# A change to a kernel

A Trainium2 kernel in Tile for eight cores. Each change is traced through the code before it is run; then its result is given, and at the end why.

## The inputs

From the reference program:

~~~python
kernel_name = 'mk_perceiver_d1_seqx_r2_0ef1a9'
~~~

The reference program's inputs, by name, type and shape, before any split over the cores:

~~~text
x: bfloat16 [1, 512, 512]
ctx_1024: bfloat16 [1, 8192, 512]
L0_xattn_Wq: bfloat16 [512, 512]
L0_xattn_bq: bfloat16 [512]
L0_xattn_Wk: bfloat16 [512, 512]
L0_xattn_bk: bfloat16 [512]
L0_xattn_Wv: bfloat16 [512, 512]
L0_xattn_bv: bfloat16 [512]
L0_xattn_We: bfloat16 [512, 512]
L0_xattn_be: bfloat16 [512]
L0_attn_W_qkva: bfloat16 [1536, 512]
L0_attn_gamma: bfloat16 [512]
L0_ffn_gate_w: bfloat16 [16, 512]
L0_ffn_w1: bfloat16 [16, 512, 512]
L0_ffn_w2: bfloat16 [16, 512, 512]
L0_ffn_shared_gu: bfloat16 [1024, 512]
L0_ffn_shared_down: bfloat16 [512, 512]
~~~

## The kernel

This version passes the check below.

~~~python
import concourse.bass as bass
import concourse.tile as tile
from concourse import mybir
BF = mybir.dt.bfloat16
F32 = mybir.dt.float32
I32 = mybir.dt.int32
ACT = mybir.ActivationFunctionType
ALU = mybir.AluOpType
AX = mybir.AxisListType
GROUPS = [list(range(8))]
SCALE = 1.0 / (32.0 ** 0.5)
LN_EPS = 1e-5
BIG = 1e26
MAGIC = float(0x5F3759DF)
TINY = LN_EPS * 1e-24 / 512.0
def input_shard_spec():
    every = ("core_a", "core_b", "hbm")
    return {
        "ctx_1024": (None, every, None),
        "L0_ffn_w1": (every, None, None),
        "L0_ffn_w2": (every, None, None),
    }
def kernel(tc, ins, outs):
    nc = tc.nc
    out = outs[0]
    pid = nc.partition_id()
    with tc.sbuf_pool(name="sb", bufs=1) as sb, \
            tc.psum_pool(name="ps", bufs=1, reuse_waits="tile") as psp, \
            tc.sbuf_pool(name="pp", bufs=6) as pp, \
            tc.manual_schedule():
        kept = {}
        def T(shape, dt, name):
            key = (name, *shape)
            if key not in kept:
                kept[key] = sb.tile(shape, dt, name=name)
            return kept[key]
        names = [0]
        def bank(b, shape=(128, 512)):
            names[0] += 1
            return psp.tile(list(shape), F32, name=f"b{names[0]}", offset=b * 2048)
        ring = [7]
        turn = [0]
        def ps_tile():
            turn[0] += 1
            return bank(ring[turn[0] % len(ring)])
        x = ins["x"][0]
        ctx = ins["ctx_1024"][0]
        xt = [T([128, 2, 512], BF, f"xt{c}") for c in range(2)]
        ctxT = [T([128, 4, 512], BF, f"ctxT{h}") for h in range(2)]
        wq = T([128, 4, 512], BF, "wq")
        wk = T([128, 4, 512], BF, "wk")
        wv = T([128, 4, 512], BF, "wv")
        we = T([128, 4, 512], BF, "we")
        w1T = [T([128, 4, 512], BF, f"w1T{e}") for e in range(2)]
        w2T = [T([128, 4, 512], BF, f"w2T{e}") for e in range(2)]
        wqg = T([128, 4, 1536], BF, "wqkvaT")
        guT = T([128, 4, 1024], BF, "guT")
        dnT = T([128, 4, 512], BF, "dnT")
        gwT = T([128, 4, 16], BF, "gwT")
        def wslice(key, lo, hi):
            return ins[key][:, lo:hi].rearrange("(k p) e -> p k e", p=128)
        def xload(c):
            nc.sync.dma_start(out=xt[c][:], in_=x[c * 256:(c + 1) * 256, :].rearrange("(q p) d -> p q d", p=128))
        xload(0)
        xload(1)
        nc.scalar.dma_start(out=wk[:, :, 0:128], in_=wslice("L0_xattn_Wk", 0, 128))
        nc.sync.dma_start_transpose(out=ctxT[0][:], in_=ctx[0:512, :])
        nc.scalar.dma_start(out=wv[:, :, 0:128], in_=wslice("L0_xattn_Wv", 0, 128))
        nc.scalar.preload_act_table_set("natural_log_exp_and_others")
        nc.sync.dma_start(out=wq[:, :, 0:128], in_=wslice("L0_xattn_Wq", 0, 128))
        nc.sync.dma_start_transpose(out=ctxT[1][:], in_=ctx[512:1024, :])
        for w, key in ((wq, "L0_xattn_Wq"), (wk, "L0_xattn_Wk"), (wv, "L0_xattn_Wv")):
            nc.sync.dma_start(out=w[:, :, 128:512], in_=wslice(key, 128, 512))
        nc.sync.dma_start(out=we[:], in_=wslice("L0_xattn_We", 0, 512))
        nc.sync.dma_start_transpose(out=wqg[:], in_=ins["L0_attn_W_qkva"][:, :])
        nc.sync.dma_start_transpose(out=gwT[:], in_=ins["L0_ffn_gate_w"][:, :])
        nc.sync.dma_start_transpose(out=guT[:], in_=ins["L0_ffn_shared_gu"][:, :])
        for e in range(2):
            nc.sync.dma_start_transpose(out=w1T[e][:], in_=ins["L0_ffn_w1"][e])
        nc.sync.dma_start_transpose(out=dnT[:], in_=ins["L0_ffn_shared_down"][:, :])
        for e in range(2):
            nc.sync.dma_start_transpose(out=w2T[e][:], in_=ins["L0_ffn_w2"][e])
        identb = T([128, 128], BF, "identb")
        nc.gpsimd.memset(identb[:], 1.0)
        nc.gpsimd.affine_select(out=identb[:], in_=identb[:], pattern=[[-1, 128]], compare_op=ALU.is_equal,
                                fill=0.0, base=0, channel_multiplier=1)
        braw = T([20, 128], BF, "braw")
        for i, key in enumerate(("L0_xattn_bk", "L0_xattn_bq", "L0_xattn_be", "L0_attn_gamma", "L0_xattn_bv")):
            nc.gpsimd.dma_start(out=braw[4 * i:4 * i + 4, :], in_=ins[key][:].rearrange("(k p) -> k p", p=128))
        bcol = T([128, 20], F32, "bcol")
        bk, bq, be, gam = (bcol[:, 4 * i:4 * i + 4] for i in range(4))
        bvh = T([128, 4], BF, "bvh")
        be2 = T([128, 4], F32, "be2")
        ones = T([128, 128], BF, "ones")
        nc.vector.memset(ones[:], 1.0 / 512.0)
        kT = T([128, 4, 1024], BF, "kT")
        qT = [T([128, 4, 256], BF, f"qT{c}") for c in range(2)]
        vaug = T([128, 8, 16, 33], BF, "vaug")
        nc.vector.memset(vaug[:, :, :, 32:33], 1.0)
        carry = [T([128, 4, 17], F32, f"carry{c}") for c in range(2)]
        nc.vector.memset(carry[0][:], 0.0)
        sel2 = T([128, 2, 32], BF, "sel2")
        nc.gpsimd.memset(sel2[:], 0.0)
        sel = sel2[:, 0, 0:16]
        own = T([128, 16], BF, "own")
        nc.gpsimd.tensor_copy(own[:], identb[:, bass.ds(pid * 16, 16)])
        def make_sel():
            self32 = T([128, 16], F32, "self32")
            nc.vector.tensor_reduce(out=self32[:], in_=identb[:].rearrange("p (r a) -> p a r", a=16), axis=AX.X, op=ALU.add)
            nc.vector.tensor_copy(sel, self32[:])
            nc.vector.tensor_copy(sel2[:, 1, 16:32], self32[:])
        epsb = T([128, 1], F32, "epsb")
        nc.vector.memset(epsb[:], LN_EPS)
        def warm(n, t):
            for i in range(n):
                nc.tensor.matmul(t[:, 0:128], lhsT=ones[:], rhs=ones[:], start=True, stop=True)
        def bc(ap, n=4):
            return ap.unsqueeze(1).to_broadcast([128, n, ap.shape[-1]])
        def rsqrt(out_, v, n, tag, eng=nc.vector):
            t = T([128, n], F32, "nr" + tag)
            eng.tensor_scalar(out=out_.bitcast(I32), in0=v.bitcast(I32), scalar1=-0.5, scalar2=MAGIC,
                              op0=ALU.mult, op1=ALU.add)
            for _ in range(2):
                eng.tensor_tensor(out=t[:], in0=out_, in1=out_, op=ALU.mult)
                if eng is nc.vector:
                    eng.scalar_tensor_tensor(out=t[:], in0=t[:], scalar=-0.5, in1=v, op0=ALU.mult, op1=ALU.mult)
                    eng.scalar_tensor_tensor(out=out_, in0=t[:], scalar=1.5, in1=out_, op0=ALU.add, op1=ALU.mult)
                else:
                    eng.tensor_tensor(out=t[:], in0=t[:], in1=v, op=ALU.mult)
                    eng.tensor_scalar(out=t[:], in0=t[:], scalar1=-0.5, scalar2=1.5, op0=ALU.mult, op1=ALU.add)
                    eng.tensor_tensor(out=out_, in0=out_, in1=t[:], op=ALU.mult)
        def biases(t):
            nc.tensor.matmul(t[:, 0:20], lhsT=braw[:], rhs=identb[0:20, 0:20], start=True, stop=True)
            nc.vector.tensor_copy(bcol[:], t[:, 0:20])
            nc.vector.tensor_copy(bvh[:], bcol[:, 16:20])
        xn0 = [T([128, 2, 512], BF, f"xn0_{c}") for c in range(2)]
        xc = [T([128, 4, 256], BF, f"xc{c}") for c in range(2)]
        mv = [T([128, 2, 2], F32, f"mv{c}") for c in range(2)]
        rstd = [T([128, 2], F32, f"rstd{c}") for c in range(2)]
        def x_stats(c, q):
            st = T([128, 2, 6], F32, f"bn{c}")
            nc.vector.bn_stats(out=st[:, q, :], in_=xt[c][:, q, :])
            nc.vector.bn_aggr(out=mv[c][:, q, :], in_=st[:, q, :])
        def x_rstd(c):
            nc.scalar.activation(rstd[c][:], mv[c][:, :, 1], ACT.Ln, bias=epsb[:])
            nc.scalar.activation(rstd[c][:], rstd[c][:], ACT.Exp, scale=-0.5)
        def x_norm(c):
            for q in range(2):
                nc.vector.tensor_scalar(out=xn0[c][:, q, :], in0=xt[c][:, q, :], scalar1=mv[c][:, q, 0:1],
                                        scalar2=rstd[c][:, q:q + 1], op0=ALU.subtract, op1=ALU.mult)
        def x_turn(c, half, t, eng="dve"):
            for i in range(2):
                m = 2 * half + i
                for q in range(2):
                    nc.tensor.matmul(t[:, i * 256 + q * 128:i * 256 + (q + 1) * 128], lhsT=xn0[c][:, q, m * 128:(m + 1) * 128],
                                     rhs=identb[:], start=(i == 0 and q == 0), stop=(i == 1 and q == 1))
            dst = xc[c][:, 2 * half:2 * half + 2, :].rearrange("p m t -> p (m t)")
            if eng == "act":
                nc.scalar.activation(dst, t, ACT.Identity)
            else:
                nc.vector.tensor_copy(dst, t)
        def q_proj(pairs, t):
            for i, (c, g) in enumerate(pairs):
                for k in range(4):
                    nc.tensor.matmul(t[:, i * 256:(i + 1) * 256], lhsT=wq[:, k, g * 128:(g + 1) * 128], rhs=xc[c][:, k, :],
                                     start=(i == 0 and k == 0), stop=(i == len(pairs) - 1 and k == 3))
            for i, (c, g) in enumerate(pairs):
                nc.vector.tensor_scalar(out=qT[c][:, g, :], in0=t[:, i * 256:(i + 1) * 256], scalar1=bq[:, g:g + 1], scalar2=None,
                                        op0=ALU.add)
        def k_proj(g, h, t, eng="dve"):
            for k in range(4):
                nc.tensor.matmul(t, lhsT=wk[:, k, g * 128:(g + 1) * 128], rhs=ctxT[h][:, k, :], start=(k == 0), stop=(k == 3))
            dst = kT[:, g, h * 512:(h + 1) * 512]
            if eng == "act":
                nc.scalar.activation(dst, t, ACT.Identity, bias=bk[:, g:g + 1])
            else:
                nc.vector.tensor_scalar(out=dst, in0=t, scalar1=bk[:, g:g + 1], scalar2=None, op0=ALU.add)
        def v_proj(g, h, t):
            for i in range(4):
                for k in range(4):
                    nc.tensor.matmul(t[:, i * 128:(i + 1) * 128], lhsT=ctxT[h][:, k, i * 128:(i + 1) * 128],
                                     rhs=wv[:, k, g * 128:(g + 1) * 128], start=(i == 0 and k == 0), stop=(i == 3 and k == 3))
            nc.vector.tensor_copy(vaug[:, 4 * h:4 * h + 4, 4 * g:4 * g + 4, 0:32],
                                  t.rearrange("p (i h e) -> p i h e", i=4, h=4))
        r1 = [[T([128, 2, 2, 128], BF, f"r1_{c}_{g}") for g in range(4)] for c in range(2)]
        r2 = [T([128, 8, 16], F32, f"r2_{c}") for c in range(2)]
        r3 = [T([128, 8, 4, 32], BF, f"r3_{c}") for c in range(2)]
        rw = [T([128, 2, 16], F32, f"rw_{c}") for c in range(2)]
        r4 = [[T([128, 512], BF, f"r4_{c}_{q}") for q in range(2)] for c in range(2)]
        r5 = [[T([128, 512], BF, f"r5_{c}_{q}") for q in range(2)] for c in range(2)]
        every = [t for c in range(2) for t in (*r1[c], r2[c], r3[c], rw[c], *r4[c], *r5[c])]
        def scores(i, c, g, ktp, safe=False):
            ts = [bank(2 * ((2 * i + pr) % 3), (128, 2, 2, 256)) for pr in range(2)]
            for kt in range(2):
                for pr in range(2):
                    for hh in range(2):
                        j = 2 * pr + hh
                        ko = (2 * ktp + kt) * 128
                        nc.tensor.matmul(ts[pr][:, hh, kt, :], lhsT=kT[32 * j:32 * j + 32, g, ko:ko + 128],
                                         rhs=qT[c][32 * j:32 * j + 32, g, :], start=not safe or kt == 0, stop=not safe)
            if safe:
                for j in range(4):
                    for kt in range(2):
                        nc.tensor.matmul(ts[j // 2][:, j % 2, kt, :], lhsT=pick[32 * j:32 * j + 32, 4 * g + j, :],
                                         rhs=mT[c][32 * j:32 * j + 32, :],
                                         start=False, stop=kt == 1)
            ps = []
            for pr in range(2):
                p = pp.tile([128, 2, 2, 256], BF, name="P")
                nc.scalar.activation(p[:], ts[pr][:], ACT.Exp, scale=SCALE)
                ps.append(p)
            return ps
        def av(g, ktp, pr, p, acc):
            for kt in range(2):
                for hh in range(2):
                    j = 2 * pr + hh
                    for qc in range(2):
                        first = ktp == 0 and pr == 0 and kt == 0 and hh == 0 and qc == 0
                        last = ktp == 3 and pr == 1 and kt == 1 and hh == 1 and qc == 1
                        nc.tensor.matmul(acc[:, qc, j, :], lhsT=p[:, hh, kt, qc * 128:(qc + 1) * 128],
                                         rhs=vaug[:, 2 * ktp + kt, 4 * g + j, :], start=first, stop=last)
        def finish_group(c, g, acc, cc, sems):
            ob = T([128, 2, 2, 128], BF, f"ob{c}_{g}")
            nc.vector.tensor_copy(ob[:, :, 0, :].rearrange("p q (h e) -> p q h e", e=32), acc[:, :, :, 0:32])
            dst = ob[:, :, 1, :].rearrange("p q (h e) -> p q h e", e=32)
            if (c, g) == (1, 3):
                nc.scalar.activation(dst, acc[:, :, :, 32:33].to_broadcast([128, 2, 4, 32]), ACT.Identity)
            else:
                sb4 = T([128, 2, 4, 1], BF, f"sb4_{c}_{g}")
                nc.vector.tensor_copy(sb4[:], acc[:, :, :, 32:33])
                nc.gpsimd.tensor_copy(dst, sb4[:].to_broadcast([128, 2, 4, 32]))
            inc = cc.remote_dma_broadcast_einops(
                r1[c][g][:].rearrange("p q v e -> p (q v e)"), ob[:].rearrange("p q v e -> p (q v e)"),
                remote_sem=sems[g], rearrange="R (S a) f -> S (R a) f")
            cc.wait_inc(sems[g], inc, acquire=[r1[c][g][:]])
        an = [T([128, 4, 32], BF, f"an{c}") for c in range(2)]
        u = [T([128, 4, 32], F32, f"u{c}") for c in range(2)]
        def merge(c, gs):
            n = len(gs)
            po = ps_tile()
            for i, g in enumerate(gs):
                r = r1[c][g]
                for v in range(2):
                    for q in range(2):
                        o = (v * n + i) * 32 + 16 * q
                        nc.tensor.matmul(po[:, o:o + 16], lhsT=r[:, q, v, :], rhs=sel,
                                         start=(i == 0 and q == 0 and v == 0), stop=(i == n - 1 and q == 1 and v == 1))
            w = n * 32
            rs = T([128, w], F32, f"rS{c}_{gs[0]}")
            sl = slice(gs[0], gs[-1] + 1)
            nc.vector.reciprocal(rs[:], po[:, w:2 * w])
            nc.vector.tensor_tensor(out=an[c][:, sl, :].rearrange("p g t -> p (g t)"), in0=po[:, 0:w], in1=rs[:], op=ALU.mult)
            nc.vector.tensor_tensor(out=u[c][:, sl, :].rearrange("p g t -> p (g t)"), in0=po[:, w:2 * w], in1=rs[:], op=ALU.max)
        xb = [T([128, 4, 2, 16], F32, f"xb{c}") for c in range(2)]
        xbc = [T([128, 4, 32], F32, f"xbc{c}") for c in range(2)]
        xbh = T([128, 4, 2, 32], BF, "xbh")
        wem = T([128, 4, 128], BF, "wem")
        def own_x(t):
            for m in range(4):
                for k in range(4):
                    nc.tensor.matmul(t[:, 256 + m:257 + m], lhsT=we[:, k, m * 128:(m + 1) * 128], rhs=bvh[:, k:k + 1],
                                     start=(m == 0 and k == 0), stop=False)
            for c in range(2):
                for m in range(4):
                    for q in range(2):
                        o = ((c * 4 + m) * 2 + q) * 16
                        nc.tensor.matmul(t[:, o:o + 16], lhsT=xt[c][:, q, m * 128:(m + 1) * 128], rhs=own[:],
                                         start=False, stop=(o == 240))
            nc.vector.tensor_tensor(out=be2[:], in0=t[:, 256:260], in1=be, op=ALU.add)
            for c in range(2):
                nc.vector.tensor_tensor(out=xb[c][:].rearrange("p m q a -> p m (q a)"),
                                        in0=t[:, c * 128:(c + 1) * 128].rearrange("p (m s) -> p m s", m=4),
                                        in1=be2[:].unsqueeze(2).to_broadcast([128, 4, 32]), op=ALU.add)
                nc.vector.tensor_copy(xbh[:, :, c, :], xb[c][:].rearrange("p m q a -> p m (q a)"))
        def centre_x(t):
            for m in range(4):
                nc.tensor.matmul(t[:, 0:64], lhsT=ones[:], rhs=xbh[:, m].rearrange("p c t -> p (c t)"), start=(m == 0), stop=(m == 3))
            for c in range(2):
                nc.vector.tensor_tensor(out=xbc[c][:], in0=xb[c][:].rearrange("p m q a -> p m (q a)"),
                                        in1=bc(t[:, c * 32:(c + 1) * 32]), op=ALU.subtract)
        def we_mean(g):
            s = T([128, 1], F32, f"wes{g}")
            nc.vector.tensor_reduce(out=s[:], in_=we[:, g, :], axis=AX.X, op=ALU.add)
            nc.vector.tensor_scalar(out=wem[:, g, :], in0=s[:].to_broadcast([128, 128]), scalar1=-1.0 / 512.0, scalar2=None,
                                    op0=ALU.mult)
        eps2 = {}
        for tag, val in (("a", TINY * 2.0 ** 42), ("f", LN_EPS)):
            eps2[tag] = T([128, 1], F32, "eps2" + tag)
            nc.vector.memset(eps2[tag][:], val)
        ln21 = T([128, 1], F32, "ln21")
        nc.vector.memset(ln21[:], 21.0 * 0.6931471805599453)
        def silu2(h, hid, n):
            t = pp.tile([128, 512], F32, name="s")
            nc.scalar.activation(t[:, 0:n], h, ACT.Tanh, scale=0.5)
            nc.vector.scalar_tensor_tensor(out=hid, in0=t[:, 0:n], scalar=1.0, in1=h, op0=ALU.add, op1=ALU.mult)
        def out_proj(c, gs, xp, first, last):
            for g in gs:
                for m in range(4):
                    wm = we[:, g, m * 128:(m + 1) * 128]
                    a = an[c][:, g, :]
                    nc.tensor.matmul(xp[:, m * 32:(m + 1) * 32], lhsT=wm, rhs=a, start=(first and g == gs[0] and m == 0), stop=False)
                    nc.tensor.matmul(xp[:, m * 32:(m + 1) * 32], lhsT=wem[:, g, :], rhs=a, start=False, stop=(last and m == 3 and g == gs[-1]))
        def out_plain(c, xq):
            for g in range(4):
                for m in range(4):
                    nc.tensor.matmul(xq[:, m * 32:(m + 1) * 32], lhsT=we[:, g, m * 128:(m + 1) * 128], rhs=an[c][:, g, :],
                                     start=(g == 0 and m == 0), stop=(g == 3 and m == 3))
        X = [{}, {}]
        def v3(ap):
            return ap.rearrange("p (m t) -> p m t", m=4)
        def inv_std(c, tag, st):
            rs = T([128, 32], F32, f"rs{tag}{c}")
            if c == 0:
                v = T([128, 32], F32, f"v{tag}{c}")
                nc.vector.tensor_scalar(out=v[:], in0=st[:, 0:32], scalar1=0.0 if tag == "a" else LN_EPS, scalar2=TINY,
                                        op0=ALU.add, op1=ALU.max)
                rsqrt(rs[:], v[:], 32, f"{tag}{c}")
            else:
                up = 2.0 ** 42 if tag == "a" else 1.0
                nc.scalar.activation(rs[:], st[:, 0:32], ACT.Ln, scale=up, bias=eps2[tag][:])
                nc.scalar.activation(rs[:], rs[:], ACT.Exp, scale=-0.5, bias=ln21[:] if tag == "a" else 0.0)
                nc.scalar.preload_act_table_set("exp_and_others")
            return rs
        def square_mean(c, tag, d):
            sq = T([128, 4, 32], BF, f"sq{tag}{c}")
            nc.vector.tensor_tensor(out=sq[:], in0=d[:], in1=d[:], op=ALU.mult)
            X[c]["sq" + tag] = sq
        def mean_mm(src):
            st = ps_tile()
            for m in range(4):
                nc.tensor.matmul(st[:, 0:32], lhsT=ones[:], rhs=src[:, m], start=(m == 0), stop=(m == 3))
            return st
        def s1_first(c, gs):
            X[c]["xp"] = ps_tile()
            out_proj(c, gs, X[c]["xp"], True, gs[-1] == 3)
        def s1_last(c):
            d = X[c]["d"] = T([128, 4, 32], F32, f"d{c}")
            nc.vector.tensor_tensor(out=d[:], in0=v3(X[c]["xp"][:, 0:128]), in1=xbc[c][:], op=ALU.add)
            square_mean(c, "a", d)
        def s2(c):
            d = X[c]["d"]
            st = mean_mm(X[c]["sqa"])
            rs = inv_std(c, "a", st)
            xn = X[c]["xn"] = T([128, 4, 32], BF, f"xn{c}")
            nc.vector.scalar_tensor_tensor(out=xn[:], in0=bc(rs[:]), scalar=TINY ** -0.5, in1=d[:], op0=ALU.min, op1=ALU.mult)
        def s2_x1(c):
            x1 = X[c]["x1"] = T([128, 4, 32], F32, f"x1_{c}")
            xq = ps_tile()
            out_plain(c, xq)
            nc.vector.tensor_tensor(out=x1[:], in0=v3(xq[:, 0:128]), in1=xb[c][:].rearrange("p m q a -> p m (q a)"), op=ALU.add)
        def s3(c, cc, sems):
            xn, x1 = X[c]["xn"], X[c]["x1"]
            if len(ring) > 2:
                ha, hv, hq = (ps_tile()[:, 0:128] for _ in range(3))
            else:
                hp = ps_tile()
                ha, hv, hq = (hp[:, i * 128:(i + 1) * 128] for i in range(3))
            for j, (h, e0) in enumerate(((ha, 8), (hv, 4), (hq, 0))):
                for i in range(4):
                    for k in range(4):
                        lone = len(ring) > 2
                        nc.tensor.matmul(h[:, i * 32:(i + 1) * 32], lhsT=wqg[:, k, (e0 + i) * 128:(e0 + i + 1) * 128], rhs=xn[:, k, :],
                                         start=(i == 0 and k == 0 and (lone or j == 0)),
                                         stop=(i == 3 and k == 3 and (lone or j == 2)))
            tz = T([128, 4, 2, 16], F32, f"tz{c}")
            a, a0 = az[c], a0z[c]
            ypl = T([128, 2, 128], F32, f"ypl{c}")
            pl, yl = ypl[:, 0, :], ypl[:, 1, :]
            nc.scalar.activation(tz[:].rearrange("p m q t -> p (m q t)"), ha, ACT.Tanh, scale=0.5)
            tv = tz[:].rearrange("p m q t -> p (m q) t")
            nc.vector.tensor_scalar(out=a[:, :, 1:16], in0=tv[:, :, 1:16], scalar1=0.5, scalar2=0.5, op0=ALU.mult, op1=ALU.add)
            nc.vector.tensor_scalar(out=a0[:, :, 0:1], in0=tv[:, :, 0:1], scalar1=0.5, scalar2=0.5, op0=ALU.mult, op1=ALU.add)
            a2 = a[:].rearrange("p s t -> p (s t)")
            nc.vector.tensor_tensor_scan(out=yl, data0=a2, data1=hv,
                                         initial=0.0, op0=ALU.mult, op1=ALU.add)
            nc.vector.tensor_tensor_scan(out=pl, data0=a2, data1=a0[:].rearrange("p s t -> p (s t)"),
                                         initial=0.0, op0=ALU.mult, op1=ALU.add)
            cy = T([128, 16], F32, f"cy{c}")
            nc.vector.tensor_copy(cy[:], ypl[:].rearrange("p v (s t) -> p (v s) t", t=16)[:, :, 15])
            inc = cc.remote_dma_broadcast_einops(r2[c][:], cy[:], remote_sem=sems[4], repeat="R p f -> S p R f")
            cc.wait_inc(sems[4], inc, acquire=[r2[c][:]])
            nc.vector.tensor_tensor(out=yl, in0=yl, in1=hq, op=ALU.mult)
            nc.vector.tensor_tensor(out=pl, in0=pl, in1=hq, op=ALU.mult)
            nc.vector.tensor_tensor(out=yl, in0=yl, in1=x1[:].rearrange("p m t -> p (m t)"), op=ALU.add)
            X[c]["pl"], X[c]["yl"] = pl, yl
            if c == 1:
                nc.vector.tensor_copy(yaz[1][:, :, 0], carry[0][:, :, 16])
        def s4(c):
            pa, ya = paz[c], yaz[c]
            rr = r2[c][:].rearrange("p r (v m q) -> p v m q r", v=2, m=4, q=2)
            nc.vector.tensor_copy(pa[:, :, 1:17].rearrange("p m (q r) -> p m q r", q=2), rr[:, 0])
            nc.vector.tensor_copy(ya[:, :, 1:17].rearrange("p m (q r) -> p m q r", q=2), rr[:, 1])
            nc.vector.tensor_tensor_scan(out=carry[c][:].rearrange("p m s -> p (m s)"),
                                         data0=pa[:].rearrange("p m s -> p (m s)"),
                                         data1=ya[:].rearrange("p m s -> p (m s)"),
                                         initial=0.0, op0=ALU.mult, op1=ALU.add)
            x2 = X[c]["x2"] = T([128, 4, 32], F32, f"x2_{c}")
            mine = carry[c][:, :, 0:16].rearrange("p m (q r) -> p m q r", q=2)[:, :, :, bass.ds(pid, 1)]
            nc.vector.tensor_tensor(out=x2[:].rearrange("p m (q t) -> p m q t", q=2),
                                    in0=X[c]["pl"].rearrange("p (m q t) -> p m q t", m=4, q=2),
                                    in1=mine.to_broadcast([128, 4, 2, 16]), op=ALU.mult)
            yl = v3(X[c]["yl"])
            x2h = X[c]["x2h"] = T([128, 4, 32], BF, f"x2h{c}")
            nc.vector.tensor_tensor(out=x2h[:], in0=x2[:], in1=yl, op=ALU.add)
            nc.vector.tensor_tensor(out=x2[:], in0=x2[:], in1=yl, op=ALU.add)
        def s5(c):
            x2 = X[c]["x2"]
            mt = mean_mm(X[c]["x2h"])
            d3 = X[c]["d3"] = T([128, 4, 32], F32, f"d{c}")
            nc.vector.tensor_tensor(out=d3[:], in0=x2[:], in1=bc(mt[:, 0:32]), op=ALU.subtract)
            square_mean(c, "f", d3)
            x2l = X[c]["x2l"] = T([128, 4, 32], BF, f"x2l{c}")
            nc.gpsimd.tensor_tensor(out=x2l[:], in0=x2[:], in1=X[c]["x2h"][:], op=ALU.subtract)
        def s6(c, cc, sems, between=lambda: None):
            d3 = X[c]["d3"]
            st = mean_mm(X[c]["sqf"])
            between()
            rs = inv_std(c, "f", st)
            xf = X[c]["xf"] = T([128, 4, 32], F32, f"xf{c}")
            xh = X[c]["xh"] = T([128, 4, 32], BF, f"xh{c}")
            nc.vector.tensor_tensor(out=xh[:], in0=d3[:], in1=bc(rs[:]), op=ALU.mult)
            inc = cc.remote_dma_broadcast_einops(r3[c][:].rearrange("p r m t -> p r (m t)"), xh[:].rearrange("p m t -> p (m t)"),
                                                 remote_sem=sems[5], repeat="R p f -> S p R f")
            cc.wait_inc(sems[5], inc, acquire=[r3[c][:]])
            nc.vector.tensor_tensor(out=xf[:], in0=d3[:], in1=bc(rs[:]), op=ALU.mult)
        def s7_router(c):
            xf = X[c]["xf"]
            lg = ps_tile()
            for k in range(4):
                nc.tensor.matmul(lg[0:32, 0:16], lhsT=xf[:, k, :], rhs=gwf[:, k, :], start=(k == 0), stop=(k == 3))
            t8 = T([32, 8], F32, f"t8{c}")
            lgs = T([32, 16], F32, f"lgs{c}")
            nc.vector.tensor_copy(lgs[:], lg[0:32, 0:16])
            nc.vector.max(out=t8[:], in_=lgs[:])
            nm = T([32, 1], F32, f"nm{c}")
            nc.vector.tensor_scalar(out=nm[:], in0=t8[:, 0:1], scalar1=-1.0, scalar2=None, op0=ALU.mult)
            ex = T([32, 16], F32, f"ex{c}")
            nc.scalar.activation(ex[:], lgs[:], ACT.Exp, bias=nm[:])
            X[c]["router"] = lgs, t8, ex
        def s7_weights(c, cc, sems):
            lgs, t8, ex = X[c]["router"]
            wt = T([32, 16], F32, f"wt{c}")
            ws = T([32, 1], F32, f"ws{c}")
            nc.vector.scalar_tensor_tensor(out=wt[:], in0=lgs[:], scalar=t8[:, 3:4], in1=ex[:], op0=ALU.is_ge, op1=ALU.mult)
            nc.vector.tensor_reduce(out=ws[:], in_=wt[:], axis=AX.X, op=ALU.add)
            nc.vector.reciprocal(ws[:], ws[:])
            nc.vector.tensor_scalar(out=wt[:], in0=wt[:], scalar1=ws[:, 0:1], scalar2=0.5, op0=ALU.mult, op1=ALU.mult)
            inc = cc.remote_dma_broadcast_einops(rw[c][:], wt[:], remote_sem=sems[6], repeat="R (q a) f -> S (R a) q f",
                                                 sizes={"a": 16})
            cc.wait_inc(sems[6], inc, acquire=[rw[c][:]])
        def s7_shared(c):
            xh = X[c]["xh"]
            gp = ps_tile()
            for i in range(8):
                for k in range(4):
                    nc.tensor.matmul(gp[:, i * 32:(i + 1) * 32], lhsT=guT[:, k, i * 128:(i + 1) * 128], rhs=xh[:, k, :],
                                     start=(i == 0 and k == 0), stop=(i == 7 and k == 3))
            sg = T([128, 128], F32, f"sg{c}")
            sh = X[c]["sh"] = T([128, 4, 32], BF, f"sh{c}")
            silu2(gp[:, 0:128], sg[:], 128)
            nc.vector.scalar_tensor_tensor(out=sh[:].rearrange("p m t -> p (m t)"), in0=sg[:], scalar=0.5, in1=gp[:, 128:256],
                                           op0=ALU.mult, op1=ALU.mult)
        def s8(c, n):
            e, i2 = divmod(n, 2)
            if n == 0:
                X[c]["hid"] = T([128, 2, 4, 256], BF, f"hid{c}")
            h = ps_tile()
            for i in range(2):
                for k in range(4):
                    io = (2 * i2 + i) * 128
                    nc.tensor.matmul(h[:, i * 256:(i + 1) * 256], lhsT=w1T[e][:, k, io:io + 128],
                                     rhs=r3[c][:, :, k, :].rearrange("p r (q a) -> p q r a", a=16),
                                     start=(i == 0 and k == 0), stop=(i == 1 and k == 3))
            t = pp.tile([128, 512], F32, name="s")
            nc.scalar.activation(t[:], h[:], ACT.Tanh, scale=0.5)
            X[c]["h", n] = t, h
        def s8_hid(c, n):
            e, i2 = divmod(n, 2)
            t, h = X[c]["h", n]
            nc.vector.scalar_tensor_tensor(out=X[c]["hid"][:, e, 2 * i2:2 * i2 + 2].rearrange("p i t -> p (i t)"), in0=t[:],
                                           scalar=1.0, in1=h[:], op0=ALU.add, op1=ALU.mult)
        def s9(c, q, e):
            if "wmy" not in X[c]:
                wmy = X[c]["wmy"] = T([128, 2, 2], F32, f"wmy{c}")
                nc.vector.tensor_copy(wmy[:], rw[c][:, :, bass.ds(pid * 2, 2)])
            wmy, hid = X[c]["wmy"], X[c]["hid"]
            o = X[c]["o", q, e] = ps_tile()
            for i in range(4):
                nc.tensor.matmul(o[:], lhsT=hid[:, e, i, 128 * q:128 * q + 128], rhs=w2T[e][:, i, :],
                                 start=(i == 0), stop=(i == 3))
            if e == 0:
                o0 = X[c]["o0", q] = pp.tile([128, 512], F32, name="s")
                nc.scalar.activation(o0[:], o[:], ACT.Identity, scale=wmy[:, q, 0:1])
        def s9_send(c, q, cc, sems):
            pt = T([128, 512], BF, f"pt{c}_{q}")
            nc.vector.scalar_tensor_tensor(out=pt[:], in0=X[c]["o", q, 1][:], scalar=X[c]["wmy"][:, q, 1:2],
                                           in1=X[c]["o0", q][:], op0=ALU.mult, op1=ALU.add)
            inc = cc.remote_dma_broadcast_einops(r4[c][q][:], pt[:], remote_sem=sems[7 + q], rearrange="R (S a) f -> S (R a) f")
            cc.wait_inc(sems[7 + q], inc, acquire=[r4[c][q][:]])
        def s10(c):
            fp = ps_tile()
            for i in range(4):
                nc.tensor.matmul(fp[0:32, :], lhsT=X[c]["sh"][:, i, :], rhs=dnT[:, i, :], start=(i == 0), stop=False)
            for m in range(4):
                for part in ("x2h", "x2l"):
                    nc.tensor.matmul(fp[0:32, m * 128:(m + 1) * 128], lhsT=X[c][part][:, m, :], rhs=identb[:],
                                     start=False, stop=(m == 3 and part == "x2l"))
            res = X[c]["res"] = T([32, 512], F32, f"res{c}")
            nc.scalar.activation(res[:], fp[0:32, :], ACT.Identity)
        def s11(c, q, cc, sems):
            fp = ps_tile()
            fo = T([32, 512], BF, f"fo{c}_{q}")
            nc.tensor.matmul(fp[0:32, :], lhsT=sel2[:, q, :], rhs=r4[c][q][:], start=True, stop=True)
            nc.vector.tensor_tensor(out=fo[:], in0=fp[0:32, :], in1=X[c]["res"][:], op=ALU.add)
            inc = cc.remote_dma_broadcast_einops(r5[c][q][:], fo[16 * q:16 * q + 16, :], remote_sem=sems[9 + q], repeat="R a f -> S (R a) f")
            cc.wait_inc(sems[9 + q], inc, acquire=[r5[c][q][:]])
            nc.sync.dma_start(out=out[0, c * 256 + q * 128:c * 256 + (q + 1) * 128, :], in_=r5[c][q][:])
        okb = [T([128, 128], BF, f"ok{c}") for c in range(2)]
        cnt = T([128, 1], F32, "cnt")
        rc = T([128, 8], F32, "rc")
        flag = T([128, 1], I32, "flag")
        def guard(c):
            nc.gpsimd.tensor_scalar(out=okb[c][:], in0=u[c][:].rearrange("p g t -> p (g t)"), scalar1=BIG, scalar2=None,
                                    op0=ALU.is_le)
        def guard_send(cc, sem):
            t = ps_tile()
            for c in range(2):
                nc.tensor.matmul(t[:, 0:128], lhsT=ones[:], rhs=okb[c][:], start=c == 0, stop=c == 1)
            junk = T([128, 128], F32, "junk")
            nc.scalar.activation(junk[:], t[:, 0:128], ACT.Identity, accum_out=cnt[:])
            inc = cc.remote_dma_broadcast_einops(rc[:].unsqueeze(2), cnt[:], remote_sem=sem, repeat="R p f -> S p R f")
            cc.wait_inc(sem, inc, acquire=[rc[:]])
        def guard_read():
            n = 8
            while n > 1:
                n //= 2
                nc.gpsimd.tensor_tensor(out=rc[:, 0:n], in0=rc[:, 0:n], in1=rc[:, n:2 * n], op=ALU.add)
            nc.gpsimd.tensor_scalar(out=flag[:], in0=rc[:, 0:1], scalar1=511.9, scalar2=None, op0=ALU.is_lt)
        def row_max(cc, sem):
            mx = T([128, 4, 16], F32, "mx")
            gm = T([128, 64], F32, "gm")
            m2 = T([128, 2], F32, "m2")
            hl = T([128, 4, 4, 2, 16], BF, "hl")
            for cq in range(4):
                c, qc = divmod(cq, 2)
                for hd in range(16):
                    g, j = divmod(hd, 4)
                    for h in range(2):
                        t = ps_tile()
                        nc.tensor.matmul(t[:], lhsT=qT[c][32 * j:32 * j + 32, g, qc * 128:(qc + 1) * 128],
                                         rhs=kT[32 * j:32 * j + 32, g, h * 512:(h + 1) * 512], start=True, stop=True)
                        nc.vector.tensor_reduce(out=m2[:, h:h + 1], in_=t[:], axis=AX.X, op=ALU.max)
                    nc.vector.tensor_tensor(out=mx[:, cq, hd:hd + 1], in0=m2[:, 0:1], in1=m2[:, 1:2], op=ALU.max)
            inc = cc.remote_dma_broadcast_einops(rm[:], mx[:].rearrange("p c h -> p (c h)"), remote_sem=sem,
                                                 repeat="R p f -> S p R f")
            cc.wait_inc(sem, inc, acquire=[rm[:]])
            nc.vector.tensor_reduce(out=gm[:], in_=rm[:].rearrange("p r f -> p f r"), axis=AX.X, op=ALU.max)
            g3 = gm[:].rearrange("p (c h) -> p c h", c=4)
            for j in range(4):
                nc.vector.tensor_copy(hl[:, :, j, 0, :], g3)
                nc.vector.tensor_tensor(out=hl[:, :, j, 1, :], in0=g3, in1=hl[:, :, j, 0, :], op=ALU.subtract)
            for cq in range(4):
                c, qc = divmod(cq, 2)
                t = ps_tile()
                nc.tensor.matmul(t[:, 0:128], lhsT=hl[:, cq].rearrange("p j v h -> p (j v h)"), rhs=identb[:], start=True, stop=True)
                nc.vector.tensor_copy(mT[c][:, qc * 128:(qc + 1) * 128], t[:, 0:128])
            nc.vector.tensor_scalar(out=pick, in0=sel.unsqueeze(2).to_broadcast([128, 16, 128]), scalar1=-1.0, scalar2=None,
                                    op0=ALU.mult)
        rm = T([128, 8, 64], F32, "rm")
        mT = [T([128, 256], BF, f"mT{c}") for c in range(2)]
        pick = wq[:].rearrange("p k (h e) -> p (k h) e", e=128)
        gwf = T([128, 4, 16], F32, "gwf")
        az, a0z, paz, yaz = ([T(sh, F32, f"{n}{c}") for c in range(2)] for n, sh in
                             (("az", [128, 8, 16]), ("a0z", [128, 8, 16]), ("paz", [128, 4, 17]), ("yaz", [128, 4, 17])))
        for t in (*az, *a0z, *paz, *yaz):
            nc.gpsimd.memset(t[:], 0.0)
        extras = []
        done = set()
        extras = []
        done = {("q", 0, 0), ("k", 0, 0), *(("q", 1, g) for g in range(1, 4))}
        def ex(key, fn, *args):
            extras.append((key, lambda: fn(*args, ps_tile()[:])))
        def pop():
            key, fn = extras.pop(0)
            fn()
            done.add(key)
        def need(*key):
            while key not in done:
                pop()
        ex(("v", 0, 0), v_proj, 0, 0)
        ex(("k", 0, 1), k_proj, 0, 1)
        ex(("v", 0, 1), v_proj, 0, 1)
        ex(("q", 1, 0), q_proj, [(1, 0)])
        for g in range(1, 4):
            ex(("q", 0, g), q_proj, [(0, g), (1, g)])
            for h in range(2):
                ex(("k", g, h), k_proj, g, h)
                ex(("v", g, h), v_proj, g, h)
        ex(("own",), own_x)
        ex(("centre",), centre_x)
        order = [(0, 0), (1, 0), (0, 1), (1, 1), (0, 2), (0, 3), (1, 2), (1, 3)]
        steps = [(c, g, ktp) for c, g in order for ktp in range(4)]
        wt_ = bank(6)
        x_stats(0, 0)
        x_stats(0, 1)
        x_rstd(0)
        x_stats(1, 0)
        x_norm(0)
        x_stats(1, 1)
        warm(55, wt_)
        x_turn(0, 0, bank(0)[:])
        x_turn(0, 1, bank(1)[:], eng="act")
        x_rstd(1)
        biases(bank(2))
        k_proj(0, 0, bank(4)[:], eng="act")
        x_norm(1)
        q_proj([(0, 0)], bank(3))
        x_turn(1, 0, bank(5)[:])
        x_turn(1, 1, bank(4)[:])
        for k in range(4):
            nc.gpsimd.tensor_scalar(out=wqg[:, k, :], in0=wqg[:, k, :], scalar1=gam[:, k:k + 1], scalar2=None, op0=ALU.mult)
        nc.gpsimd.tensor_copy(gwf[:], gwT[:])
        with tc.collective(replica_groups=GROUPS, shared_outs=[t[:] for t in (rc, *every)], sems=23) as cc:
            sems = [cc.sems[0:11], cc.sems[11:22]]
            P = {}
            acc = {}
            def do_av(i, pr):
                c, g, ktp = steps[i]
                need("v", g, ktp // 2)
                if (c, g) not in acc:
                    acc[c, g] = bank(6, (128, 2, 4, 33))
                av(g, ktp, pr, P[i][pr], acc[c, g])
                if ktp == 3 and pr == 1:
                    finish_group(c, g, acc[c, g], cc, sems[c])
            s0, s1 = sems
            plan = [
                (53, lambda: merge(0, [0, 1, 2, 3])),
                (54, lambda: (s1_first(0, [0, 1, 2, 3]), s1_last(0))),
                (55, lambda: s2(0)),
                (56, lambda: s2_x1(0)),
                (57, lambda: s3(0, cc, s0)),
                (60, lambda: merge(1, [0, 1])),
                (61, lambda: s4(0)),
                (62, lambda: s5(0)),
                (63, lambda: s6(0, cc, s0)),
            ]
            dve = {8: make_sel, 10: lambda: we_mean(0), 12: lambda: we_mean(1), 14: lambda: we_mean(2), 15: lambda: we_mean(3),
                   }
            n = len(steps)
            before, after = (1, 1, 1), (0, 0, 0)
            ring[:] = [6]
            for i in range(n + 1):
                if i < n:
                    c, g, ktp = steps[i]
                    need("q", c, g)
                    need("k", g, ktp // 2)
                    P[i] = scores(i, c, g, ktp)
                if i >= 2:
                    do_av(i - 2, 1)
                def slot(s):
                    if extras:
                        if s:
                            pop()
                    else:
                        while plan and plan[0][0] <= 2 * i + s and i < n:
                            plan.pop(0)[1]()
                early = i >= 1 and steps[i - 1][2] == 0
                if i < 3:
                    for _ in range(before[i]):
                        pop()
                else:
                    slot(early)
                if i == 0:
                    ring[:] = [7]
                if i == 3:
                    nc.scalar.preload_act_table_set("exp_and_others")
                if i >= 1:
                    do_av(i - 1, 0)
                if i < 3:
                    for _ in range(after[i]):
                        pop()
                else:
                    slot(not early)
                if i in dve:
                    dve[i]()
            do_av(n - 1, 1)
            assert not plan and not extras
            ring[:] = [0, 1, 2, 3, 4, 5]
            turn[0] = -1
            s7_shared(0)
            merge(1, [2])
            s1_first(1, [0, 1, 2])
            s7_router(0)
            guard(0)
            s8(0, 0)
            nc.scalar.preload_act_table_set("natural_log_exp_and_others")
            s7_weights(0, cc, s0)
            s8_hid(0, 0)
            merge(1, [3])
            out_proj(1, [3], X[1]["xp"], False, True)
            s1_last(1)
            s2(1)
            s2_x1(1)
            s3(1, cc, s1)
            s8(0, 1)
            s8(0, 2)
            s8_hid(0, 1)
            s8_hid(0, 2)
            s8(0, 3)
            nc.scalar.preload_act_table_set("natural_log_exp_and_others")
            guard(1)
            s10(0)
            guard_send(cc, cc.sems[22])
            s4(1)
            s8_hid(0, 3)
            s9(0, 0, 0)
            s5(1)
            s9(0, 0, 1)
            s9_send(0, 0, cc, s0)
            s6(1, cc, s1, lambda: s9(0, 1, 0))
            s7_shared(1)
            s7_router(1)
            s9(0, 1, 1)
            s9_send(0, 1, cc, s0)
            guard_read()
            s8(1, 0)
            s8_hid(1, 0)
            s7_weights(1, cc, s1)
            s8(1, 1)
            s8_hid(1, 1)
            s11(0, 0, cc, s0)
            s8(1, 2)
            s8_hid(1, 2)
            s8(1, 3)
            s11(0, 1, cc, s0)
            s8_hid(1, 3)
            s9(1, 0, 0)
            s9(1, 1, 0)
            s9(1, 0, 1)
            s9_send(1, 0, cc, s1)
            s9(1, 1, 1)
            s9_send(1, 1, cc, s1)
            s10(1)
            s11(1, 0, cc, s1)
            s11(1, 1, cc, s1)
        redo = nc.values_load(flag[0:1, 0:1], min_val=0, max_val=1, skip_runtime_bounds_check_because="a comparison's result")
        with tc.If(redo > 0):
            with tc.collective(replica_groups=GROUPS, shared_outs=[t[:] for t in (rm, *every)], sems=23) as cc:
                sems = [cc.sems[0:11], cc.sems[11:22]]
                ring[:] = [7]
                row_max(cc, cc.sems[22])
                for c in range(2):
                    sm = sems[c]
                    X[c] = {}
                    for g in range(4):
                        ac = bank(6, (128, 2, 4, 33))
                        for ktp in range(4):
                            ps = scores(ktp, c, g, ktp, safe=True)
                            for pr in range(2):
                                av(g, ktp, pr, ps[pr], ac)
                        finish_group(c, g, ac, cc, sm)
                    ring[:] = [0, 1, 2, 3, 4, 5]
                    merge(c, [0, 1, 2, 3])
                    s1_first(c, [0, 1, 2, 3])
                    s1_last(c)
                    s2(c)
                    s2_x1(c)
                    s3(c, cc, sm)
                    s4(c)
                    s5(c)
                    s6(c, cc, sm)
                    s7_shared(c)
                    s7_router(c)
                    s7_weights(c, cc, sm)
                    for n in range(4):
                        s8(c, n)
                        s8_hid(c, n)
                    for q in range(2):
                        for e in range(2):
                            s9(c, q, e)
                        s9_send(c, q, cc, sm)
                    s10(c)
                    for q in range(2):
                        s11(c, q, cc, sm)
                    ring[:] = [7]
~~~

## The check

Each version is built for the chip and then run in the instruction-level simulator with its race detector on. The run must end, and the outputs must be finite and agree with the reference within bounds. A version can fail by a data race, a semaphore race, a deadlock, NaN or inf, wrong values, a read of memory that it has not written, or a refusal by the build. The simulator fills memory that was never written with NaN and refuses most reads of bytes that still belong to an earlier tile. Tile gives a tile its slot at its first write; tiles of one tag take their slots in the order in which the code first writes them, while other ready work may be reordered; a deadlock over slots is found when the kernel is built.

## Change 1, to the kernel above

~~~diff
--- before.py
+++ after.py
@@ -403,9 +403,10 @@
             x2h = X[c]["x2h"] = T([128, 4, 32], BF, f"x2h{c}")
             nc.vector.tensor_tensor(out=x2h[:], in0=x2[:], in1=yl, op=ALU.add)
             nc.vector.tensor_tensor(out=x2[:], in0=x2[:], in1=yl, op=ALU.add)
-        def s5(c):
+        def s5(c, between=lambda: None):
             x2 = X[c]["x2"]
             mt = mean_mm(X[c]["x2h"])
+            between()
             d3 = X[c]["d3"] = T([128, 4, 32], F32, f"d{c}")
             nc.vector.tensor_tensor(out=d3[:], in0=x2[:], in1=bc(mt[:, 0:32]), op=ALU.subtract)
             square_mean(c, "f", d3)
@@ -455,6 +456,9 @@
                 for k in range(4):
                     nc.tensor.matmul(gp[:, i * 32:(i + 1) * 32], lhsT=guT[:, k, i * 128:(i + 1) * 128], rhs=xh[:, k, :],
                                      start=(i == 0 and k == 0), stop=(i == 7 and k == 3))
+            X[c]["gp"] = gp
+        def s7_sh(c):
+            gp = X[c]["gp"]
             sg = T([128, 128], F32, f"sg{c}")
             sh = X[c]["sh"] = T([128, 4, 32], BF, f"sh{c}")
             silu2(gp[:, 0:128], sg[:], 128)
@@ -497,16 +501,19 @@
                                            in1=X[c]["o0", q][:], op0=ALU.mult, op1=ALU.add)
             inc = cc.remote_dma_broadcast_einops(r4[c][q][:], pt[:], remote_sem=sems[7 + q], rearrange="R (S a) f -> S (R a) f")
             cc.wait_inc(sems[7 + q], inc, acquire=[r4[c][q][:]])
-        def s10(c):
-            fp = ps_tile()
-            for i in range(4):
-                nc.tensor.matmul(fp[0:32, :], lhsT=X[c]["sh"][:, i, :], rhs=dnT[:, i, :], start=(i == 0), stop=False)
+        def s10x(c):
+            fp = X[c]["fp"] = ps_tile()
             for m in range(4):
                 for part in ("x2h", "x2l"):
                     nc.tensor.matmul(fp[0:32, m * 128:(m + 1) * 128], lhsT=X[c][part][:, m, :], rhs=identb[:],
-                                     start=False, stop=(m == 3 and part == "x2l"))
-            res = X[c]["res"] = T([32, 512], F32, f"res{c}")
-            nc.scalar.activation(res[:], fp[0:32, :], ACT.Identity)
+                                     start=(m == 0 and part == "x2h"), stop=False)
+        def s10d(c, ks=range(4)):
+            fp = X[c]["fp"]
+            for i in ks:
+                nc.tensor.matmul(fp[0:32, :], lhsT=X[c]["sh"][:, i, :], rhs=dnT[:, i, :], start=False, stop=(i == 3))
+            if 3 in ks:
+                res = X[c]["res"] = T([32, 512], F32, f"res{c}")
+                nc.scalar.activation(res[:], fp[0:32, :], ACT.Identity)
         def s11(c, q, cc, sems):
             fp = ps_tile()
             fo = T([32, 512], BF, f"fo{c}_{q}")
@@ -634,113 +641,102 @@
                     finish_group(c, g, acc[c, g], cc, sems[c])
             s0, s1 = sems
             plan = [
-                (53, lambda: merge(0, [0, 1, 2, 3])),
-                (54, lambda: (s1_first(0, [0, 1, 2, 3]), s1_last(0))),
-                (55, lambda: s2(0)),
-                (56, lambda: s2_x1(0)),
-                (57, lambda: s3(0, cc, s0)),
-                (60, lambda: merge(1, [0, 1])),
-                (61, lambda: s4(0)),
-                (62, lambda: s5(0)),
-                (63, lambda: s6(0, cc, s0)),
+                (51, lambda: merge(0, [0, 1, 2, 3])),
+                (52, lambda: (s1_first(0, [0, 1, 2, 3]), s1_last(0))),
+                (53, lambda: s2(0)),
+                (54, lambda: s2_x1(0)),
+                (56, lambda: s3(0, cc, s0)),
+                (60, lambda: s4(0)),
+                (61, lambda: s5(0)),
+                (62, lambda: s6(0, cc, s0)),
             ]
             dve = {8: make_sel, 10: lambda: we_mean(0), 12: lambda: we_mean(1), 14: lambda: we_mean(2), 15: lambda: we_mean(3),
                    }
             n = len(steps)
-            before, after = (1, 1, 1), (0, 0, 0)
             ring[:] = [6]
+            def place(h):
+                while not extras and plan and plan[0][0] <= h:
+                    plan.pop(0)[1]()
             for i in range(n + 1):
                 if i < n:
                     c, g, ktp = steps[i]
                     need("q", c, g)
                     need("k", g, ktp // 2)
                     P[i] = scores(i, c, g, ktp)
-                if i >= 2:
-                    do_av(i - 2, 1)
-                def slot(s):
-                    if extras:
-                        if s:
-                            pop()
-                    else:
-                        while plan and plan[0][0] <= 2 * i + s and i < n:
-                            plan.pop(0)[1]()
-                early = i >= 1 and steps[i - 1][2] == 0
-                if i < 3:
-                    for _ in range(before[i]):
-                        pop()
+                if i >= 1:
+                    do_av(i - 1, 0)
+                if i == 3:
+                    nc.scalar.preload_act_table_set("exp_and_others")
+                if extras:
+                    pop()
                 else:
-                    slot(early)
+                    place(2 * i)
                 if i == 0:
                     ring[:] = [7]
-                if i == 3:
-                    nc.scalar.preload_act_table_set("exp_and_others")
                 if i >= 1:
-                    do_av(i - 1, 0)
-                if i < 3:
-                    for _ in range(after[i]):
-                        pop()
-                else:
-                    slot(not early)
+                    do_av(i - 1, 1)
+                place(2 * i + 1)
                 if i in dve:
                     dve[i]()
-            do_av(n - 1, 1)
             assert not plan and not extras
-            ring[:] = [0, 1, 2, 3, 4, 5]
+            ring[:] = [0, 1, 2, 3, 4, 5, 7, 6]
             turn[0] = -1
             s7_shared(0)
-            merge(1, [2])
+            merge(1, [0, 1, 2])
+            s7_sh(0)
+            nc.scalar.preload_act_table_set("natural_log_exp_and_others")
+            s7_router(0)
             s1_first(1, [0, 1, 2])
-            s7_router(0)
             guard(0)
-            s8(0, 0)
-            nc.scalar.preload_act_table_set("natural_log_exp_and_others")
-            s7_weights(0, cc, s0)
-            s8_hid(0, 0)
             merge(1, [3])
+            s10x(0)
             out_proj(1, [3], X[1]["xp"], False, True)
             s1_last(1)
+            s7_weights(0, cc, s0)
+            s10d(0, range(2))
             s2(1)
             s2_x1(1)
+            s10d(0, range(2, 4))
             s3(1, cc, s1)
-            s8(0, 1)
-            s8(0, 2)
-            s8_hid(0, 1)
-            s8_hid(0, 2)
-            s8(0, 3)
+            for n in range(3):
+                s8(0, n)
+            for n in range(3):
+                s8_hid(0, n)
             nc.scalar.preload_act_table_set("natural_log_exp_and_others")
             guard(1)
-            s10(0)
             guard_send(cc, cc.sems[22])
             s4(1)
+            s5(1, lambda: s9(0, 0, 0))
+            s6(1, cc, s1, lambda: s9(0, 1, 0))
+            s7_shared(1)
+            s7_sh(1)
+            s7_router(1)
+            s8(0, 3)
             s8_hid(0, 3)
-            s9(0, 0, 0)
-            s5(1)
+            guard_read()
+            s10x(1)
+            s8(1, 0)
+            s8_hid(1, 0)
             s9(0, 0, 1)
             s9_send(0, 0, cc, s0)
-            s6(1, cc, s1, lambda: s9(0, 1, 0))
-            s7_shared(1)
-            s7_router(1)
-            s9(0, 1, 1)
-            s9_send(0, 1, cc, s0)
-            guard_read()
-            s8(1, 0)
-            s8_hid(1, 0)
             s7_weights(1, cc, s1)
             s8(1, 1)
             s8_hid(1, 1)
-            s11(0, 0, cc, s0)
+            s9(0, 1, 1)
+            s9_send(0, 1, cc, s0)
             s8(1, 2)
             s8_hid(1, 2)
             s8(1, 3)
+            s8_hid(1, 3)
+            s11(0, 0, cc, s0)
+            s9(1, 0, 0)
             s11(0, 1, cc, s0)
-            s8_hid(1, 3)
-            s9(1, 0, 0)
             s9(1, 1, 0)
             s9(1, 0, 1)
             s9_send(1, 0, cc, s1)
             s9(1, 1, 1)
             s9_send(1, 1, cc, s1)
-            s10(1)
+            s10d(1)
             s11(1, 0, cc, s1)
             s11(1, 1, cc, s1)
         redo = nc.values_load(flag[0:1, 0:1], min_val=0, max_val=1, skip_runtime_bounds_check_because="a comparison's result")
@@ -770,6 +766,7 @@
                     s5(c)
                     s6(c, cc, sm)
                     s7_shared(c)
+                    s7_sh(c)
                     s7_router(c)
                     s7_weights(c, cc, sm)
                     for n in range(4):
@@ -779,7 +776,8 @@
                         for e in range(2):
                             s9(c, q, e)
                         s9_send(c, q, cc, sm)
-                    s10(c)
+                    s10x(c)
+                    s10d(c)
                     for q in range(2):
                         s11(c, q, cc, sm)
                     ring[:] = [7]
~~~

### Trace

1. The hunks, in order.
 - `s5` gains `between()`, after `mean_mm` and before the read of `mt`.
 - `s7_shared` keeps only the matmuls and stores `X[c]["gp"]`. `s7_sh` reads that bank and writes `sg{c}`, `sh{c}`.
 - `s10` splits. `s10x` takes `fp` from `ps_tile()` and writes the x2h/x2l part. `s10d` adds the `dnT` part and copies to `res{c}`.
 - The plan moves earlier and drops `merge(1, [0, 1])`. The main loop does both `do_av(i - 1, ...)` halves in one trip.
 - The tail ring becomes eight banks, `[0, 1, 2, 3, 4, 5, 7, 6]`, and the calls are reordered.
 - The fallback block calls `s7_sh`, `s10x`, `s10d`.

2. Main loop. Does each trip have its data? `do_av(i - 1, 0)` and `do_av(i - 1, 1)` read `P[i - 1]`, built one trip earlier. At i=0 neither runs. `pop()` puts v(0,0) in bank 6, then the ring becomes `[7]`. At i=1 `acc` takes bank 6 after `v_proj` was evacuated. At i=32 only `do_av(31, ...)` runs, so step 31 is complete before the tail. Scores use banks 0, 2 and 4 with two banks each, `acc` uses bank 6, and plan work uses bank 7. These sets are disjoint.

3. Plan. `extras` holds 4 + 15 + 2 = 21 entries, at least one popped per trip, so it is empty by trip 20. Group (0,3) is steps 20 to 23; its `finish_group` runs at i=24 through `do_av(23, 1)`. `merge(0, ...)` has h=51 and is placed by `place(51)` in trip 25, after it. The last entry, 62, is placed at i=31. The assert holds. `x2`, `x2h` and `x2l` of c=0 come from `s4` and `s5` at 60 and 61, ahead of every tail reader.

4. `merge(1, [0, 1, 2])`: w = 96, so `po[:, 96:192]` is inside one bank. Group (1,2) is steps 24 to 27, finished at trip 28. The write of `an[1][:, 0:3, :]` precedes `s1_first(1, [0, 1, 2])`. Group 3 is written by `merge(1, [3])` before `out_proj(1, [3], ...)`. This closes.

5. Accumulation order in `s10x`/`s10d`. The first matmul has `start=(m == 0 and part == "x2h")`. The Trainium skill's PSUM page says such a matmul clears the bits over the whole bank for the written quadrant, and later matmuls without it overwrite clear columns and add to set ones. Columns 128 to 511 are therefore overwritten by their own x2h, then x2l adds, then `dnT` adds. The sum is right as long as no other matmul uses that bank between `s10x` and `s10d`. That condition needs the ring counted.

6. Ring count for the tail, from `turn[0] = -1`; index t takes `ring[t % 8]`.
 - t0 `gp` of `s7_shared(0)` bank 0; t1 `merge` bank 1; t2 router bank 2; t3 `xp` bank 3; t4 `merge(1, [3])` bank 4; t5 `fp` of `s10x(0)` bank 5.
 - t6 `s2(1)` bank 7; t7 `s2_x1(1)` bank 6; t8 to t10 `s3(1)` banks 0, 1, 2.
 - t11 to t13 `s8(0, 0..2)` banks 3, 4, 5; t14 `guard_send` bank 7.
 Is `fp` of c=0 still open at t13? `s10d(0, range(2, 4))` precedes `s3(1)` and issues the copy to `res0`, so its last use comes before t13. `xp` at t3 is read by `s1_last(1)` before t11. Both close.

7. Continuing the count.
 - t15 `mt` of `s5(1)` bank 6; t16 `s9(0, 0, 0)` bank 0; t17 `st` of `s6(1)` bank 1; t18 `s9(0, 1, 0)` bank 2.
 - t19 `gp` of `s7_shared(1)` bank 3; t20 router bank 4; t21 `s8(0, 3)` bank 5.
 - t22 `fp` of `s10x(1)`: 22 mod 8 = 6, bank 7.
 - t23 `s8(1, 0)` bank 6; t24 `s9(0, 0, 1)` bank 0; t25 `s8(1, 1)` bank 1; t26 `s9(0, 1, 1)` bank 2; t27 `s8(1, 2)` bank 3; t28 `s8(1, 3)` bank 4; t29 `s11(0, 0)` bank 5.
 - t30 `o` of `s9(1, 0, 0)`: 30 mod 8 = 6, bank 7.
 Has `fp` of c=1 been finished by t30? `s10d(1)` stands after `s9_send(1, 1, cc, s1)`, which follows t34 (`s9(1, 1, 1)`). It is not finished. Bank 7 is handed to `o` while `fp` still has four matmuls and one activation read to come.

8. Consequence. `bank` makes a fresh tile with `offset=b * 2048`, in a pool with `reuse_waits="tile"`. The first write of `o` must wait for the release of the earlier tile on those bytes, `fp` of c=1. That release depends on all accessors of `fp`, including the matmuls `nc.tensor.matmul(fp[0:32, :], lhsT=X[c]["sh"][:, i, :], ...)` of `s10d(1)` and the copy into `res1`. Under `manual_schedule()` those matmuls come after the `s9(1, 0, 0)` matmuls on the tensor queue, and the skill's tensor page says MATMULs stay in program order. The `o` matmul waits on an instruction behind itself: a cycle, independent of timing. Were the wait not taken, `o` would overwrite the partial sum and `s10d(1)` would add to the wrong data.

9. The `pp` tag `s`, six slots. Order: sh(0), three `s8(0, n)`, o0(0,0), o0(0,1), sh(1), `s8(0, 3)`, `s8(1, 0)`, `s8(1, 1)`, `s8(1, 2)`, `s8(1, 3)`. By the eleventh, o0(0,0) too has had its last read, `s9_send(0, 0)`, earlier. By the twelfth so has o0(0,1), read by `s9_send(0, 1)`, also earlier. No trouble here.

10. `hid` readiness. `s9(0, 0, 0)` reads e=0, written by `s8_hid(0, 0)` and `s8_hid(0, 1)`. `s9(0, 0, 1)` needs n=2 and 3; `s8_hid(0, 3)` precedes it. In the fallback `s10x` is followed at once by `s10d`, so no wrap occurs.

11. Weighing. The `pp` slots, the plan and the accumulation flags hold. The wrap of the eight-bank ring onto the open `fp` of c=1 (t22 and t30, both bank 7) is certain on every schedule. The expected first failure is a wait cycle over bank 7, found at the build or as a hang; wrong values are the lesser possibility if the tile reuse does not wait.

Verdict before the run: it deadlocks (chance of passing: 4 in 100).

### Result

The version deadlocked.

~~~text
concourse.bass_interp.DeadlockException: Deadlock detected!
Tile b139_2368 (needed by I-2369, InstMatmult from kernel.py::493) is waiting for a slot of tag 'offset=14336 bytes=2048 bufs=1 align_bytes=32' of pool 'ps' (bufs=1); all of that tag's slots are held by b131_2275.
If the tiles on a line above must be live at the same time, raise bufs= for their tag or give some of them another tag.
If tiles on the same bytes must be live at the same time, give one of them other bytes, for example with offset= or a larger ring window.
Core 0, ins I-2370, InstMatmult from kernel.py::493 deadlocked waiting for instruction I-2369, InstMatmult from kernel.py::493 to start in instruction I-2370
Core 0, ins I-2371, InstMatmult from kernel.py::493 deadlocked waiting for instruction I-2370, InstMatmult from kernel.py::493 to start in instruction I-2371
Core 0, ins I-2374, InstActivation from kernel.py::497 deadlocked waiting for instruction I-2372, InstMatmult from kernel.py::493 to complete in instruction I-2374
Core 0, ins I-2377, InstMatmult from kernel.py::520 deadlocked waiting for instruction I-2372, InstMatmult from kernel.py::493 to start in instruction I-2377
Core 0, ins I-2378, InstTensorTensor from kernel.py::521 deadlocked waiting for instruction I-2377, InstMatmult from kernel.py::520 to complete in instruction I-2378
Core 0, ins I-2379, InstRemoteDMABroadcastHostgenTriggerAnt from kernel.py::522 deadlocked waiting for instruction I-2378, InstTensorTensor from kernel.py::521 to complete in instruction I-2379
Core 0, ins I-2380, InstRemoteWaitInc from kernel.py::523 deadlocked waiting for instruction I-2379, InstRemoteDMABroadcastHostgenTriggerAnt from kernel.py::522 to complete in instruction I-2380
Core 0, ins I-2381, InstDMACopy from kernel.py::524 deadlocked waiting for instruction I-2380, InstRemoteWaitInc from kernel.py::523 to complete in instruction I-2381
Core 0, ins I-2383, InstMatmult from kernels/tile_own_6
~~~

## Trying a fix

Steps 7 and 8 found this. Tile b139_2368 is `o` of `s9(1, 0, 0)` at t30, needed by matmul I-2369; the holder b131_2275, eight names earlier, is `fp` of `s10x(1)` at t22. Offset 14336 is bank 7. `s10d(1)` must finish before t30.

~~~diff
--- before.py
+++ after.py
@@ -729,4 +729,5 @@
             s8(1, 3)
             s8_hid(1, 3)
+            s10d(1)
             s11(0, 0, cc, s0)
             s9(1, 0, 0)
@@ -737,5 +738,4 @@
             s9(1, 1, 1)
             s9_send(1, 1, cc, s1)
-            s10d(1)
             s11(1, 0, cc, s1)
             s11(1, 1, cc, s1)
~~~

`s10d(1)` now stands between t28 and t29, so its matmuls and the copy to `res1` precede the write of `o` at t30. Its input `sh1` comes from `s7_sh(1)`, long before. The move draws no bank and no `pp` slot, so the counts stay; t29 to t36 find their banks' last readers earlier in the code. The remaining risk is a race or value fault in the reordered tail that the deadlock hid. Chance of passing: 88 in 100.

The patched version passed the check.

The pass confirms that finishing `fp` before t30 removes the slot cycle, and no second fault showed in that run; the patched version was not run on a chip. The patch cures the fault. It gives up the late place of `s10d(1)`: its matmuls and the copy to `res1` now stand ahead of `s11(0, 0)` and the c=1 `s9` calls. Placing `s10d(1)` just after `s11(0, 0)` would also precede t30 in the code.

## Why change 1 failed

The rule that decides the case: one slot per bank is freed only after the tile's last access, and with the tensor matmuls held to their written order, a last access that is or needs a matmul written behind the waiter can never come. It rests on the message's bufs=1 and Tile's release rule. Before the change, `s10` allocated, filled and read `fp` in one call, so no later `ps_tile()` could come round to its bank while the sum was open.

On a chip. The build stops while the instructions are being ordered, so no program exists and nothing reaches a chip.

The trace in hindsight. Steps 7 and 8 decided it, and they hold. Step 11's "certain on every schedule" is sure only of the two allocations: that `fp` is still open at t30 rests on the written order, which step 8 names. Step 9's list stops at the twelfth `s` tile; the two `o0` tiles of c=1 follow as thirteenth and fourteenth, written after the reads of the first twelve, so its finding stands, and the patched version leaves that order alone. Step 8 names `reuse_waits="tile"`, whose definition is not printed; the message confirms the wait as one for a slot of pool `ps`. Step 11 left open whether the build stops or wrong values follow: the tool stopped on the slot wait. The alternative of an overwritten partial sum was not run.

To carry over. When a tile stays open across other calls that draw from the same ring, as a PSUM accumulation does once it is split, count the allocations between its first write and its last access. If that span reaches the ring length, the next tile on those bytes waits for an access written after its own first write, and in a fixed order that is a deadlock when that access is, or needs, an instruction behind the first write on its engine.
